# A change to a kernel

A Trainium2 kernel in raw Bass. Each change is traced through the code before it is run; then its result is given, and at the end why.

## The inputs

From the reference program:

~~~python
kernel_name = 'mk_adaln_ffn_d1_seqx_r8_5de5d0'
~~~

The reference program's inputs, by name, type and shape:

~~~text
x: float32 [32, 32, 256]
cond_2048: float32 [32, 256]
L0_cond_ada_w: float32 [256, 1536]
L0_cond_ada_b: float32 [1536]
L0_cond_qkv_w: float32 [256, 6144]
L0_cond_qkv_b: float32 [6144]
L0_cond_out_w: float32 [2048, 256]
L0_cond_out_b: float32 [256]
L0_cond_ffn_w1: float32 [256, 1024]
L0_cond_ffn_b1: float32 [1024]
L0_cond_ffn_w2: float32 [1024, 256]
L0_cond_ffn_b2: float32 [256]
L0_ffn_w1: float32 [1024, 256]
L0_ffn_g1: float32 [256]
L0_ffn_w2: float32 [1024, 256]
L0_ffn_g2: float32 [256]
L0_ffn_w3: float32 [256, 1024]
L0_ffn_g3: float32 [1024]
~~~

## The kernel

This version passes the check below. Parts that the changes do not touch are left out, as marked.

~~~python
from contextlib import ExitStack
import concourse.bass as bass
from concourse import mybir
F32 = mybir.dt.float32
F32R = mybir.dt.float32r
BF16 = mybir.dt.bfloat16
ALU = mybir.AluOpType
ACT = mybir.ActivationFunctionType
AX = mybir.AxisListType
P = 128
LN_EPS = 1e-6
RMS_EPS = 1e-8
QUANT_FLOOR = 1e-4
ROUND = 1.5 * 2.0 ** 23
ATANH_HALF = 0.5493061443340549
TERN_ORDER = (2, 0, 1)
FFN_STEPS = 30
class Count:
    def __init__(self, sem, start=0):
        self.sem, self.start, self.n = sem, start, 0
    def up(self, instruction):
        instruction.then_inc(self.sem, 1)
        self.n += 1
        return self.start + self.n
def adaln_bitffn(nc, x, cond, ada_w, ada_b, qkv_w, qkv_b, out_w, out_b, ffn_w1, ffn_b1, ffn_w2, ffn_b2,
                 w1, g1, w2, g2, w3, g3, out):
    NB, TB, D = x.shape
    T = NB * TB
    NT = T // P
    KD = D // P
    INNER = out_w.shape[0]
    DH = P
    H = INNER // DH
    HG = 4
    NG = H // HG
    GC = HG * DH
    MLP = ffn_w1.shape[1]
    MT = MLP // P
    BPT = P // TB
    SM_SCALE = float(DH) ** -0.5
    QT = 2 * P
    NQ = T // QT
    QB = QT // TB
    NPROJ = HG + 2
    HALVES = 2
    HW = GC // HALVES
    MC = MLP // 2
# ... lines 48 to 52 left out
    ffn1_d = ffn_w1.rearrange("(k p) c -> p k c", p=P)
    ffn2_d = ffn_w2.rearrange("(m p) c -> p m c", p=P)
    tern_d = [w1.rearrange("(n p) d -> p n d", p=P), w2.rearrange("(n p) d -> p n d", p=P),
              w3.rearrange("(n p) h -> p n h", p=P)]
    gate_rows_d = nc.dram_tensor("gate_rows_scratch", (NB, 2 * D), F32, kind="Internal").ap()
    gate_tiles_d = gate_rows_d.rearrange("(t j) c -> j t c", j=BPT)
    def row(ap1d, n=P):
        return ap1d.rearrange("(a c) -> a c", a=1).broadcast_to([n, ap1d.shape[0]])
    with ExitStack() as ctx:
        def sb(name, shape, dt=F32):
            return ctx.enter_context(nc.sbuf_tensor(name, shape, dt))
        def sem(name):
            return ctx.enter_context(nc.semaphore(name))
# ... lines 66 to 69 left out
        NBIAS = 6 * KD + 3 * H + MT
# ... lines 71 to 78 left out
        CH = 2 * KD * HW
        VW = KD * GC
        SLOT = HALVES * CH
# ... lines 82 to 87 left out
        f1_hi = sb("f1_hi", [P, KD, MLP], F32R)
        f1_lo = sb("f1_lo", [P, KD, MLP], F32R)
# ... lines 90 to 108 left out
        w12t = sb("w12t", [P, 2, KD, MLP], BF16)
        w3t = sb("w3t", [P, MT, D], BF16)
# ... lines 111 to 117 left out
        ratio = sb("ratio", [P, 3, 2])
        alpha = sb("alpha", [P, 3])
# ... lines 120 to 139 left out
        TW = MLP * KD
        work = sb("work", [P, 2 * TW + HG * D])
        bf_work = sb("bf_work", [P, 8 * D])
# ... lines 143 to 150 left out
        sq_dump = work[:, 2 * TW + 3 * D:2 * TW + 4 * D]
        q_bf = bf_work[:, 0:2 * D].bitcast(BF16).rearrange("p (s i d) -> p s i d", s=2, i=2)
        qt_bf = bf_work[:, 2 * D:4 * D].bitcast(BF16).rearrange("p (s j t) -> p s j t", s=2, j=2 * KD)
        hq_bf = bf_work[:, 4 * D:6 * D].bitcast(BF16)
        hqt_bf = bf_work[:, 6 * D:8 * D].bitcast(BF16).rearrange("p (m t) -> p m t", m=MT)
        hsq_dump = work[:, TW + MLP:TW + MLP + 2 * D].bitcast(BF16)
        w12_early = w12t[:, :, :, :].rearrange("p i k m -> p (i k m)").bitcast(F32)
        ada_w_sb = work[:, 0:KD * 6 * D].rearrange("p (k c) -> p k c", k=KD)
        tern_stage = [work[:, 0:TW], work[:, TW:2 * TW], w12_early]
        f1_stage, f2_stage = work[:, TW:2 * TW], work[:, 0:TW]
        xn = bf_work[:, 0:4 * D].rearrange("p (s d) -> p s d", s=4)
        bv_rep = xa[:, :, :].rearrange("p a b -> p (a b)").rearrange("p (h d) -> p h d", h=HG)
        gate_rows = gate1[0:NB, :, :].rearrange("p a b -> p (a b)")
        gate_bias = gate2[0:NB, :, :].rearrange("p a b -> p (a b)")
        tern = [bf_work[:, 4 * D:8 * D].bitcast(BF16), tern_b[:, :]]
        abs_dump = tern_b[:, :]
        cond_rows = scores[0:NB, :, :, :].rearrange("p a b c -> p (a b c)")
        bias_rows = v_sb[0:NBIAS, 0, 0:P]
        bank = [ctx.enter_context(nc.psum_tensor(f"bank{i}", [P, 512], F32)) for i in range(8)]
# ... lines 170 to 172 left out
        wide_bank = bank[5:7]
        turn_bank = bank[7]
# ... lines 175 to 180 left out
        ada1_in = sem("ada1_in")
        ada2_in = sem("ada2_in")
        gate_bias_in = sem("gate_bias_in")
        rows_in = sem("rows_in")
        x_in = [sem(f"x_in{i}") for i in range(NQ)]
        qkw_in = [sem(f"qkw_in{c}") for c in range(HALVES)]
        vw_in = sem("vw_in")
        wo_in = sem("wo_in")
        tern_in = [sem(f"tern_in{i}") for i in range(3)]
        f1_in = sem("f1_in")
        f2_in = sem("f2_in")
        gates_out = sem("gates_out")
        gate1_in = sem("gate1_in")
        gate2_in = sem("gate2_in")
        turned0 = sem("turned0")
        cols_made = sem("cols_made")
        ada_mm = sem("ada_mm")
        ada_made = sem("ada_made")
        gate_mm = sem("gate_mm")
# ... lines 200 to 205 left out
        x_turned = sem("x_turned")
# ... lines 207 to 215 left out
        f1_hi_made = sem("f1_hi_made")
        f1_lo_made = sem("f1_lo_made")
# ... lines 218 to 222 left out
        tern_ready = sem("tern_ready")
        tern_turned = sem("tern_turned")
        tern_kept = sem("tern_kept")
        ratio_ready = sem("ratio_ready")
        ln_done = sem("ln_done")
        bv_ready = sem("bv_ready")
        bv_mm = sem("bv_mm")
# ... lines 230 to 287 left out
        def _(sp):
            def load_qk(hg, c):
                for s in range(2):
                    c0 = s * INNER + hg * GC + c * HW
                    sp.dma_start(w_stage[:, c * CH + s * KD * HW:c * CH + (s + 1) * KD * HW].rearrange(
                        "p (k c) -> p k c", k=KD), qkvw_d[:, :, c0:c0 + HW]).then_inc(qkw_in[c], 16)
            def load_v(hg):
                c0 = 2 * INNER + hg * GC
                sp.dma_start(w_stage[:, SLOT:].rearrange("p (k c) -> p k c", k=KD),
                             qkvw_d[:, :, c0:c0 + GC]).then_inc(vw_in, 16)
            def load_next_qk(u, hg):
                for c in range(HALVES):
                    sp.wait_ge(qk_hi, HALVES * u + c + 1)
                    sp.wait_ge(qk_lo, HALVES * u + c + 1)
                    load_qk((hg + 1) % NG, c)
            def load_next_v(u, hg):
                sp.wait_ge(vw_hi, u + 1)
                sp.wait_ge(vw_lo, u + 1)
                load_v((hg + 1) % NG)
            def load_wo(hg):
                sp.dma_start(wo_stage[:, :, :], wo_d[:, hg * HG:(hg + 1) * HG, :]).then_inc(wo_in, 16)
            def load_next_wo(u, hg):
                sp.wait_ge(wo_hi_made, u + 1)
                sp.wait_ge(wo_lo_made, u + 1)
                load_wo((hg + 1) % NG)
            def load_gate(dst, i, Q, done):
                for j in range(BPT):
                    sp.dma_start(dst[j * TB:(j + 1) * TB, :, :],
                                 gate_tiles_d[j, bass.ds(2 * Q, 2), i * D:(i + 1) * D].unsqueeze(0).broadcast_to(
                                     [TB, 2, D])).then_inc(done, 16)
# ... lines 318 to 336 left out
            for dst, src in ((out_b_row[:, :], out_b), (b2_row[:, :], ffn_b2), (g12_row[:, 0, :], g1),
                             (g12_row[:, 1, :], g2), (g3_row[:, :], g3)):
                sp.dma_start(dst, row(src)).then_inc(rows_in, 16)
            sp.wait_ge(gate_mm, 1)
            sp.dma_start(tern_stage[0], tern_d[0]).then_inc(tern_in[0], 16)
            load_next_qk(1, 1)
            load_next_v(1, 1)
            sp.wait_ge(bv_mm, 1)
            load_next_wo(0, 0)
            sp.dma_start(tern_stage[1], tern_d[1]).then_inc(tern_in[1], 16)
            sp.wait_ge(gate_rows_made, 1)
            sp.dma_start(gate_rows_d, gate_rows).then_inc(gates_out, 16)
            sp.wait_ge(gates_out, 16)
            load_gate(gate1, 0, 0, gate1_in)
            load_gate(gate2, 1, 0, gate2_in)
            load_next_qk(2, 2)
            load_next_v(2, 2)
            sp.wait_ge(bv_mm, 2)
            load_next_wo(1, 1)
            sp.wait_ge(tern_ready, 2)
            sp.dma_start(f2_stage.rearrange("p (m c) -> p m c", m=MT), ffn2_d).then_inc(f2_in, 16)
            load_next_qk(3, 3)
            sp.wait_ge(bv_mm, 3)
            load_next_wo(2, 2)
            load_next_v(3, 3)
            sp.wait_ge(tern_ready, 3)
            sp.dma_start(f1_stage.rearrange("p (k c) -> p k c", k=KD), ffn1_d).then_inc(f1_in, 16)
            def store(b, t):
                sp.wait_ge(out_ready, 2 * b + t + 1)
                sp.dma_start(out_d[:, bass.ds(2 * b + t, 1), :], xin[:, bass.ds(2 * b + t, 1), :]).then_inc(out_sent, 16)
            sp.wait_ge(bv_mm, NG)
            with sp.Fori(0, NQ - 1) as g:
                Q = g + 1
                for hg in range(NG):
                    load_next_qk(NG * Q + hg, hg)
                    if hg == 1:
# ... lines 373 to 384 left out
        def _(pe):
            def passes(pairs):
                return [(a, c) for a, b, c, d in pairs] + [(a, d) for a, b, c, d in pairs] + \
                       [(b, c) for a, b, c, d in pairs]
            def three_pass(dst, pairs, start=True, stop=True):
                seq = passes(pairs)
                for i, (l, r) in enumerate(seq):
                    mm = pe.matmul(dst, l, r, start=start and i == 0, stop=stop and i == len(seq) - 1)
                return mm
            def qk_unit(u, h, first=False):
                c, r = h // (HG // HALVES), h % (HG // HALVES)
                if r == 0:
                    pe.wait_ge(qk_hi, HALVES * u + c + 1)
                    pe.wait_ge(qk_lo, HALVES * u + c + 1)
                if h >= 2:
                    pe.wait_ge(qk_kept, 2 * HG * u + 2 * (h - 1))
                elif not first:
                    pe.wait_ge(v_kept, 2 * u - 1 + h)
                for s in range(2):
                    cols = [slice(c * CH + (s * KD + k) * HW + r * P, c * CH + (s * KD + k) * HW + (r + 1) * P)
                            for k in range(KD)]
                    mm = three_pass(proj_bank[h % 2][:, s * QT:(s + 1) * QT],
                                    [(w_hi[:, cols[k]], w_lo[:, cols[k]], x1_hi[:, k, :], x1_lo[:, k, :])
                                     for k in range(KD)])
                mm.then_inc(projected, 1)
            def x1_wait(Q):
                pe.wait_ge(x1_hi_made, Q + 1)
                pe.wait_ge(x1_lo_made, Q + 1)
            def v_unit(u, t):
                if t == 0:
                    pe.wait_ge(vw_hi, u + 1)
                    pe.wait_ge(vw_lo, u + 1)
                pe.wait_ge(qk_kept, 2 * HG * u + 2 * HG - 2 + 2 * t)
                tok = slice(t * P, (t + 1) * P)
                cols = [slice(SLOT + k * GC, SLOT + (k + 1) * GC) for k in range(KD)]
                three_pass(proj_bank[t][:, :],
                           [(x1_hi[:, k, tok], x1_lo[:, k, tok], w_hi[:, cols[k]], w_lo[:, cols[k]])
                            for k in range(KD)]).then_inc(projected, 1)
            def score(u, t, first=False):
                pe.wait_ge(qk_kept, 2 * HG * (u + 1))
                if not first:
                    pe.wait_ge(at_lo_made, 2 * u - 1 + t)
                tok = slice(t * P, (t + 1) * P)
                for h in range(HG):
                    mm = pe.matmul(att_bank[t][:, h * P:(h + 1) * P], q_t[:, h, tok], k_t[:, h, tok],
                                   start=True, stop=True)
                mm.then_inc(scored, 1)
            def attend(u, t):
                pe.wait_ge(v_kept, 2 * u + t + 1)
                pe.wait_ge(probs_turned, BPT * (2 * u + t + 1))
                for h in range(HG):
                    mm = pe.matmul(att_bank[t][:, h * P:(h + 1) * P], v_sb[:, t, h * P:(h + 1) * P],
                                   probs_t[:, t, h, :], start=True, stop=True)
                mm.then_inc(attended, 1)
            def out_proj(u, t, hg):
                if t == 0:
                    pe.wait_ge(wo_hi_made, u + 1)
                    pe.wait_ge(wo_lo_made, u + 1)
                pe.wait_ge(at_hi_made, 2 * u + t + 1)
                pe.wait_ge(at_lo_made, 2 * u + t + 1)
                three_pass(out_bank[:, t * D:(t + 1) * D],
                           [(at_hi[:, t, h, :], at_lo[:, t, h, :], wo_hi[:, h, :], wo_lo[:, h, :])
                            for h in range(HG)], start=(hg == 0 and t == 0),
                           stop=(hg == NG - 1 and t == 1)).then_inc(out_mm, 1)
            pe.wait_ge(ident_made, 2)
            pe.wait_ge(cond_in, 16)
# ... lines 451 to 453 left out
            def ada_cols(dst, first):
                for j in range(2 * KD):
                    for k in range(KD):
                        c0 = first + j * P
                        mm = pe.matmul(dst[:, j * NB:(j + 1) * NB], ada_w_sb[:, k, c0:c0 + P], cond_t[:, k, :],
                                       start=(k == 0), stop=(k == KD - 1))
                mm.then_inc(ada_mm, 1)
            def x_turn(i):
                pe.wait_ge(xn_ready, 2 * (i + 1))
                if i >= 2:
                    pe.wait_ge(x1_ready, i - 1)
                dst = (turn_bank, wide_bank[0])[i % 2]
                for k in range(KD):
                    for j in range(2):
                        mm = pe.transpose(dst[:, k * QT + j * P:k * QT + (j + 1) * P],
                                          xn[:, 2 * (i % 2) + j, k * P:(k + 1) * P], ident[:, :])
                mm.then_inc(x_turned, 1)
            pe.wait_ge(cols_made, 1)
            pe.wait_ge(ada1_in, 16)
# ... lines 473 to 476 left out
            def gates():
                pe.wait_ge(ada_made, 2)
                for j, c0 in enumerate((2 * D, 5 * D)):
                    for k in range(KD):
                        mm = pe.matmul(side[0:NB, j * D:(j + 1) * D], cond_t[:, k, :], ada_w_sb[:, k, c0:c0 + D],
                                       start=(k == 0), stop=(k == KD - 1))
                mm.then_inc(gate_mm, 1)
            def bv_product(hg):
                pe.wait_ge(bv_ready, hg + 1)
                pe.wait_ge(wo_in, 16 * (hg + 1))
                if hg == 0:
                    pe.wait_ge(gate_rows_made, 1)
                elif hg == 2:
                    pe.wait_ge(abs_read, 1)
                else:
                    pe.wait_ge(bv_added, hg)
                for h in range(HG):
                    mm = pe.matmul(side[:, 0:D], bv_rep[:, h, :], wo_stage[:, h, :],
                                   start=(h == 0), stop=(h == HG - 1))
                mm.then_inc(bv_mm, 1)
            def tern_totals():
                pe.wait_ge(abs_ready, 3)
                pe.wait_ge(bv_added, 2)
                pe.matmul(side[:, 0:3], ones[:, :], abs_sum[:, :], start=True, stop=True).then_inc(abs_total, 1)
            def tern_turn(p):
                pe.wait_ge(tern_ready, p + 1)
                if p == 0:
                    pe.wait_ge(x1_ready, NQ)
                else:
                    pe.wait_ge(tern_kept, 2 * p)
                for b in range(2):
                    dst = (wide_bank[0], turn_bank)[b][:, :].bitcast(BF16)
                    for m in range(MT):
                        c0 = b * MLP + m * P if TERN_ORDER[p] == 2 else m * D + b * P
                        src = tern[p % 2][:, c0:c0 + P]
                        mm = pe.transpose(dst[:, m * P:(m + 1) * P], src, ident_bf[:, :])
                    mm.then_inc(tern_turned, 1)
            x_turn(0)
            x1_wait(0)
            for hg in range(NG):
                for h in range(HG):
                    qk_unit(hg, h, first=(hg == 0))
                if hg == 0:
                    x_turn(1)
                v_unit(hg, 0)
                if hg >= 1:
                    for t in range(2):
                        attend(hg - 1, t)
                v_unit(hg, 1)
                if hg == 0:
                    pe.wait_ge(ada2_in, 16)
                    ada_cols(side, 3 * D)
                else:
                    if hg < 3:
                        x_turn(hg + 1)
                    else:
                        tern_turn(1)
                    for t in range(2):
                        out_proj(hg - 1, t, hg - 1)
                    bv_product(hg)
                for t in range(2):
                    score(hg, t, first=(hg == 0))
                if hg == 0:
                    gates()
                    bv_product(0)
                elif hg == 1:
                    tern_totals()
                elif hg == 2:
                    tern_turn(0)
                else:
                    tern_turn(2)
            def x2_turn(b):
                pe.wait_ge(xn2_ready, 2 * b + 2)
                for k in range(KD):
                    for j in range(2):
                        mm = pe.transpose(turn_bank[:, k * QT + j * P:k * QT + (j + 1) * P],
                                          xn2[:, j, k * P:(k + 1) * P], ident[:, :])
                mm.then_inc(x2_turned, 1)
            def ffn1(b):
                pe.wait_ge(f1_lo_made, KD)
                pe.wait_ge(x2_hi_made, b + 1)
                pe.wait_ge(x2_lo_made, b + 1)
# ... lines 559 to 568 left out
            def ffn2(b, t):
                pe.wait_ge(h_hi_made, (MT // 2) * (b + 1))
                pe.wait_ge(h_lo_made, (MT // 2) * (b + 1))
                pe.wait_ge(f2_lo_made, 2)
                pe.wait_ge(x2_scaled, b + 1)
                tok = slice(t * P, (t + 1) * P)
                three_pass(ffn2_bank[t][:, 0:D],
                           [(h_hi[:, m, tok], h_lo[:, m, tok], f2_hi[:, m, :], f2_lo[:, m, :])
                            for m in range(MT)]).then_inc(ffn2_mm, 1)
            def q_turn(b, t):
                pe.wait_ge(q_ready, 2 * b + t + 1)
                pe.wait_ge(ffn2_read, 2 * b + 2)
                if t == 1:
                    pe.wait_ge(q_kept, 2 * b + 1)
                dst = turn_bank[:, t * D:(t + 1) * D].bitcast(BF16)
                for i in range(2):
                    for k in range(KD):
                        mm = pe.transpose(dst[:, (i * KD + k) * P:(i * KD + k + 1) * P],
                                          q_bf[:, t, i, k * P:(k + 1) * P], ident_bf[:, :])
                mm.then_inc(q_turned, 1)
            def z_product(b, t, c):
                if c == 0:
                    pe.wait_ge(q_kept, 2 * b + t + 1)
                if t + c > 0:
                    pe.wait_ge(h_ready, 4 * b + 2 * t + c)
                for i in range(2):
                    for k in range(KD):
                        mm = pe.matmul(wide_bank[i][:, :], qt_bf[:, t, i * KD + k, :], w12t[:, i, k, c * MC:(c + 1) * MC],
                                       start=(k == 0), stop=(k == KD - 1))
                mm.then_inc(z_mm, 1)
            def hq_turn(b, t):
                pe.wait_ge(hq_ready, 2 * b + t + 1)
                if t == 0:
                    pe.wait_ge(q_kept, 2 * b + 2)
                else:
                    pe.wait_ge(hq_kept, 2 * b + 1)
                dst = turn_bank[:, :].bitcast(BF16)
                for m in range(MT):
                    mm = pe.transpose(dst[:, m * P:(m + 1) * P], hq_bf[:, m * P:(m + 1) * P], ident_bf[:, :])
                mm.then_inc(hq_turned, 1)
            def last_product(b, t):
                pe.wait_ge(hq_kept, 2 * b + t + 1)
                pe.wait_ge(h_ready, 4 * b + 4)
                for m in range(MT):
                    mm = pe.matmul(wide_bank[t][:, 0:D], hqt_bf[:, m, :], w3t[:, m, :],
                                   start=(m == 0), stop=(m == MT - 1))
                mm.then_inc(last_mm, 1)
# ... lines 616 to 691 left out
        def _(dve):
            own = Count(startup_steps)
            def after(n):
                dve.wait_ge(startup_steps, n)
            dve.wait_ge(ident_made, 2)
            dve.tensor_copy(ident_bf[:, :], ident[:, :]).then_inc(ident_bf_made, 1)
            def x_stats(i):
                dve.wait_ge(x_in[i], 16)
                for t in (2 * i, 2 * i + 1):
                    n = own.up(dve.bn_stats(bn[:, t, :], xin[:, t, :]))
                for t in (2 * i, 2 * i + 1):
                    after(n)
                    n = own.up(dve.bn_aggr(mv[:, t, :], bn[:, t, :]))
                after(n)
                dve.tensor_scalar(var_eps[:, 2 * i:2 * i + 2], mv[:, 2 * i:2 * i + 2, 1], LN_EPS, None,
                                  ALU.add).then_inc(var_ready, 1)
            def x_norm(i):
                dve.wait_ge(rstd_ready, i + 1)
                if i >= 2:
                    dve.wait_ge(x_turned, i - 1)
                for t in (2 * i, 2 * i + 1):
                    dve.tensor_scalar(xn[:, t % 4, :], xin[:, t, :], mv[:, t, 0:1], rstd[:, t:t + 1], ALU.subtract,
                                      ALU.mult).then_inc(xn_ready, 1)
            def x1_scale(i):
                def cols(j):
                    return ada_t[:, j:j + KD, i * QB:(i + 1) * QB].unsqueeze(3).broadcast_to([P, KD, QB, TB])
                dve.wait_ge(x_turned, i + 1)
                place = (i - 1) % NQ
                d4 = x1[:, :, place * QT:(place + 1) * QT].rearrange("p k (b t) -> p k b t", b=QB)
                s4 = (turn_bank, wide_bank[0])[i % 2][:, :].rearrange("p (k b t) -> p k b t", k=KD, b=QB)
                n = own.up(dve.tensor_tensor(d4, s4, cols(KD), ALU.mult))
                after(n)
                dve.tensor_tensor(d4, d4, cols(0), ALU.add).then_inc(x1_ready, 1)
            def x1_split(Q, place):
                src = x1[:, :, bass.ds(place * QT, QT)]
                dve.tensor_copy(x1_hi[:, :, :], src).then_inc(x1_hi_made, 1)
                dve.wait_ge(x1_hi_made, Q + 1)
                dve.tensor_tensor(x1_lo[:, :, :], src, x1_hi[:, :, :].bitcast(F32), ALU.subtract).then_inc(x1_lo_made, 1)
            def ada_columns(i, src):
                dve.wait_ge(ada_mm, i + 1)
                dst = ada_t[:, 2 * KD * i:2 * KD * (i + 1), :]
                first = 3 * KD * i
                n = own.up(dve.tensor_tensor(
                    dst, src[:, 0:2 * KD * NB].rearrange("p (j b) -> p j b", j=2 * KD),
                    bias_cols[:, first:first + 2 * KD].unsqueeze(2).broadcast_to([P, 2 * KD, NB]), ALU.add))
                after(n)
                dve.tensor_scalar(dst[:, KD:, :], dst[:, KD:, :], 1.0, None, ALU.add).then_inc(ada_made, 1)
            def split_qk(u, c, first=False):
                s = slice(c * CH, (c + 1) * CH)
                dve.wait_ge(qkw_in[c], 32 * (u + 1))
                if not first:
                    dve.wait_ge(projected, NPROJ * (u - 1) + 2 * (c + 1))
                dve.tensor_copy(w_hi[:, s], w_stage[:, s]).then_inc(qk_hi, 1)
            def split_v(u, first=False):
                dve.wait_ge(vw_in, 16 * (u + 1))
                if not first:
                    dve.wait_ge(projected, NPROJ * u)
                dve.tensor_copy(w_hi[:, SLOT:], w_stage[:, SLOT:]).then_inc(vw_hi, 1)
            def split_wo(u, first=False):
                dve.wait_ge(wo_in, 16 * (u + 1))
                if not first:
                    dve.wait_ge(out_mm, 2 * u)
                dve.tensor_copy(wo_hi[:, :, :], wo_stage[:, :, :]).then_inc(wo_hi_made, 1)
            def bv_columns(hg):
                c0 = QKVB + 2 * H + hg * HG
                if hg >= 1:
                    dve.wait_ge(bv_mm, hg)
                dve.tensor_copy(bv_rep, bias_cols[:, c0:c0 + HG].unsqueeze(2).broadcast_to([P, HG, P])).then_inc(
                    bv_ready, 1)
            def bv_add(hg):
                dve.wait_ge(bv_mm, hg + 1)
                if hg == 0:
                    dve.wait_ge(rows_in, 16 * 5)
                else:
                    dve.wait_ge(bv_added, hg)
                dve.tensor_tensor(out_b_row[:, :], out_b_row[:, :], wide_bank[1][:, 0:D], ALU.add).then_inc(bv_added, 1)
            def tern_thresholds():
                dve.wait_ge(abs_total, 1)
                dve.tensor_scalar(abs_mean[:, :], wide_bank[1][:, 0:3], 1.0 / (MLP * D), None, ALU.mult).then_inc(abs_read, 1)
                dve.wait_ge(abs_read, 1)
                for j, sign in enumerate((ATANH_HALF, -ATANH_HALF)):
# ... lines 773 to 779 left out
                after(n)
                dve.tensor_tensor(ratio[:, :, 0], ratio[:, :, 0], ratio[:, :, 1], ALU.mult).then_inc(ratio_ready, 1)
            def tern_make(p):
                i, dst = TERN_ORDER[p], tern[p % 2]
                if p >= 2:
                    dve.wait_ge(tern_turned, 2 * (p - 1))
                n = own.up(dve.tensor_scalar(dst, tern_stage[i], thr[:, i, 1:2], None, ALU.is_lt))
                after(n)
                dve.scalar_tensor_tensor(dst, tern_stage[i], thr[:, i, 0:1], dst, ALU.is_gt,
                                         ALU.subtract).then_inc(tern_ready, 1)
            def tern_keep(p):
                i = TERN_ORDER[p]
                for b in range(2):
                    dve.wait_ge(tern_turned, 2 * p + b + 1)
                    src = (wide_bank[0], turn_bank)[b][:, :].bitcast(BF16)
                    if i < 2:
                        ins = dve.tensor_copy(w12t[:, i, b, :], src)
                    else:
                        ins = dve.tensor_copy(w3t[:, :, b * P:(b + 1) * P], src.rearrange("p (m c) -> p m c", m=MT))
                    ins.then_inc(tern_kept, 1)
            def keep_v(u, t, first=False):
                dve.wait_ge(projected, NPROJ * u + HG + t + 1)
                if not first:
                    dve.wait_ge(attended, 2 * u - 1 + t)
                dve.tensor_copy(v_sb[:, t, :], proj_bank[t][:, :]).then_inc(v_kept, 1)
            def softmax_shift(u, t):
                sc = scores[:, t, :, :]
                dve.wait_ge(gathered, BPT * (2 * u + t + 1))
                dve.tensor_reduce(row_max[:, t, :], sc, AX.X, ALU.max).then_inc(max_ready, 1)
                dve.wait_ge(max_ready, 2 * u + t + 1)
                dve.tensor_tensor(sc, sc, row_max[:, t, :].unsqueeze(2).broadcast_to([P, HG, TB]),
                                  ALU.subtract).then_inc(shifted, 1)
            def softmax_norm(u, t):
                sc = scores[:, t, :, :]
# ... lines 814 to 821 left out
                for j in range(BPT):
                    r = slice(j * TB, (j + 1) * TB)
                    dve.transpose(probs_t[r, t, :, r], sc[r, :, :]).then_inc(probs_turned, 1)
            def softmax(u):
                for t in range(2):
                    softmax_shift(u, t)
                for t in range(2):
                    softmax_norm(u, t)
            def at_low(u, t):
                dve.wait_ge(at_hi_made, 2 * u + t + 1)
                dve.tensor_tensor(at_lo[:, t, :, :], att_bank[t][:, :].rearrange("p (h c) -> p h c", h=HG),
                                  at_hi[:, t, :, :].bitcast(F32), ALU.subtract).then_inc(at_lo_made, 1)
            dve.wait_ge(turned0, 1)
            dve.tensor_copy(cond_t[:, :, :].rearrange("p k b -> p (k b)"),
# ... lines 836 to 864 left out
            dve.wait_ge(gate_bias_in, 32)
            dve.tensor_tensor(gate_rows, wide_bank[1][0:NB, :], gate_bias, ALU.add).then_inc(gate_rows_made, 1)
            softmax(0)
            x_norm(2)
# ... lines 869 to 886 left out
                at_low(1, t)
            for t in range(2):
                keep_v(2, t)
            bv_columns(2)
            split_v(3)
            x1_scale(3)
            split_wo(2)
            tern_make(0)
            bv_add(2)
            tern_make(1)
            softmax(2)
            for c in range(HALVES):
                split_qk(4, c)
            for t in range(2):
                at_low(2, t)
            tern_keep(0)
            for t in range(2):
                keep_v(3, t)
            bv_columns(3)
            split_v(4)
            dve.wait_ge(projected, NPROJ * NG)
            dve.wait_ge(x1_ready, NQ)
            x1_split(1, 0)
            split_wo(3)
            tern_make(2)
            tern_keep(1)
            bv_add(3)
            tern_keep(2)
            dve.wait_ge(bv_added, NG)
            maxima = [None, None]
            def ffn_after(n):
                dve.wait_ge(ffn_steps, n)
            def residual(b, steps):
                dve.wait_ge(gate1_in, 16 * BPT * (b + 1))
                dve.wait_ge(out_mm, 2 * NG * (b + 1))
                for t in range(2):
                    dve.tensor_tensor(xa[:, t, :], out_bank[:, t * D:(t + 1) * D], out_b_row[:, :], ALU.add).then_inc(
# ... lines 924 to 938 left out
            def x2_norm(b, t):
                dve.wait_ge(rstd2_ready, 2 * b + t + 1)
                dve.tensor_scalar(xn2[:, t, :], xa[:, t, :], mv[:, t, 0:1], rstd[:, t:t + 1], ALU.subtract,
                                  ALU.mult).then_inc(xn2_ready, 1)
            def x2_scale(b):
                dve.wait_ge(x2_turned, b + 1)
                def cols(j):
                    return ada_t[:, 2 * KD + j:3 * KD + j, bass.ds(b * QB, QB)].unsqueeze(3).broadcast_to([P, KD, QB, TB])
                d4 = x2.rearrange("p k (b t) -> p k b t", b=QB)
                s4 = turn_bank[:, :].rearrange("p (k b t) -> p k b t", k=KD, b=QB)
                dve.tensor_tensor(d4, s4, cols(KD), ALU.mult).then_inc(x2_scaled, 1)
                dve.wait_ge(x2_scaled, b + 1)
                dve.tensor_tensor(d4, d4, cols(0), ALU.add).then_inc(x2_ready, 1)
            def x2_low(b):
                dve.wait_ge(x2_hi_made, b + 1)
                dve.tensor_tensor(x2_lo[:, :, :], x2, x2_hi[:, :, :].bitcast(F32), ALU.subtract).then_inc(x2_lo_made, 1)
            def h_high(b, j):
                dve.wait_ge(gelu_done, MT * b + 2 * j + 2)
                dve.tensor_copy(h_hi[:, 2 * j:2 * j + 2, :], hf[:, 2 * j:2 * j + 2, :]).then_inc(h_hi_made, 1)
            def ffn_residual(b, t, steps):
                if t == 0:
                    dve.wait_ge(gate2_in, 16 * BPT * (b + 1))
                dve.wait_ge(ffn2_mm, 2 * b + t + 1)
                dve.tensor_tensor(ffn_tmp, ffn2_bank[t][:, 0:D], b2_row[:, :], ALU.add).then_inc(ffn2_read, 1)
                dve.wait_ge(ffn2_read, 2 * b + t + 1)
                dve.tensor_tensor(ffn_tmp, ffn_tmp, gate2[:, t, :], ALU.mult).then_inc(gate2_read, 1)
                dve.wait_ge(gate2_read, 2 * b + t + 1)
                dve.tensor_tensor(xa[:, t, :], xa[:, t, :], ffn_tmp, ALU.add).then_inc(xc_ready, 1)
                dve.wait_ge(xc_ready, 2 * b + t + 1)
            def quantise_max(b, t, steps):
                xc = xa[:, t, :]
                n = steps.up(dve.tensor_tensor(xg[:, t], xc.unsqueeze(1).broadcast_to([P, 2, D]), g12_row[:, :, :],
                                               ALU.mult))
                ffn_after(n)
                maxima[t] = steps.up(dve.tensor_reduce(amax[:, t, :], xg[:, t], AX.X, ALU.max, apply_absolute_value=True))
                dve.wait_ge(sq_ready, 2 * b + t + 1)
                dve.tensor_scalar(mean_sq[:, t:t + 1], sq_sum[:, t:t + 1], 1.0 / D, RMS_EPS, ALU.mult,
                                  ALU.add).then_inc(ms_ready, 1)
            def quantise_round(b, t, steps):
# ... lines 978 to 984 left out
                n = steps.up(dve.tensor_scalar(qscale[:, t, :], qrec[:, t, :], rms[:, t:t + 1], 127.0, ALU.mult,
                                               ALU.mult))
                dve.wait_ge(ln_done, 1)
                steps.up(dve.scalar_tensor_tensor(deq[:, t, :], qmax[:, t, :], 0.5 / 127.0, alpha[:, 0:2], ALU.mult,
                                                  ALU.mult))
# ... lines 990 to 993 left out
            def hidden(b, t, c):
                cols = slice(c * MC, (c + 1) * MC)
                dve.wait_ge(silu_done, 4 * b + 2 * t + c + 1)
                dve.scalar_tensor_tensor(h_sb[:, t, cols], wide_bank[1][:, :], deq[:, t, 1:2], swish[:, cols],
                                         ALU.mult, ALU.mult).then_inc(h_ready, 1)
            def hidden_max(b, t, steps):
                h = h_sb[:, t, :]
                dve.wait_ge(h_ready, 4 * b + 2 * t + 2)
                dve.wait_ge(hsq_ready, 2 * b + t + 1)
                dve.tensor_scalar(hmean_sq[:, t:t + 1], hsq_sum[:, t:t + 1], 1.0 / MLP, RMS_EPS, ALU.mult,
                                  ALU.add).then_inc(hms_ready, 1)
                n = steps.up(dve.tensor_tensor(h, h, g3_row[:, :], ALU.mult))
                ffn_after(n)
                maxima[t] = steps.up(dve.tensor_reduce(hamax[:, t:t + 1], h, AX.X, ALU.max, apply_absolute_value=True))
# ... lines 1008 to 1022 left out
            def output(b, t, steps):
                tile = xin[:, bass.ds(2 * b + t, 1), :]
                dve.wait_ge(last_mm, 2 * b + t + 1)
                dve.scalar_tensor_tensor(tile, wide_bank[t][:, 0:D].unsqueeze(1), hdeq[:, t:t + 1], tile,
                                         ALU.mult, ALU.add).then_inc(out_ready, 1)
            with dve.Fori(0, NQ - 1) as g:
# ... lines 1029 to 1091 left out
                for t in range(2):
                    keep_v(u + 3, t)
                dve.wait_ge(projected, NPROJ * (u + NG))
                x1_split(g + 2, g + 1)
                output(g, 0, steps)
# ... lines 1097 to 1129 left out
        def _(act):
            def keep_qk(u, hg, h):
                act.wait_ge(projected, NPROJ * u + h + 1)
                for s, dst in enumerate((q_t, k_t)):
                    c = QKVB + s * H + hg * HG + h
                    act.activation(dst[:, h, :], proj_bank[h % 2][:, s * QT:(s + 1) * QT], ACT.Identity,
                                   bias=bias_cols[:, c:c + 1]).then_inc(qk_kept, 1)
            def gather(u, t):
                act.wait_ge(scored, 2 * u + t + 1)
                src = att_bank[t][:, :].rearrange("p (h c) -> p h c", h=HG)
                for j in range(BPT):
                    r = slice(j * TB, (j + 1) * TB)
                    act.copy(scores[r, t, :, :], src[r, :, r]).then_inc(gathered, 1)
            def exponent(u, t):
                act.wait_ge(shifted, 2 * u + t + 1)
                act.activation(scores[:, t, :, :], scores[:, t, :, :], ACT.Exp, scale=SM_SCALE).then_inc(exp_done, 1)
            def at_high(u, t):
                act.wait_ge(attended, 2 * u + t + 1)
                act.copy(at_hi[:, t, :, :], att_bank[t][:, :].rearrange("p (h c) -> p h c", h=HG)).then_inc(at_hi_made, 1)
            def keep_and_exponent(u, hg):
                keep_qk(u, hg, 0)
                exponent(u - 1, 0)
                keep_qk(u, hg, 1)
                exponent(u - 1, 1)
                keep_qk(u, hg, 2)
                keep_qk(u, hg, 3)
            def tern_abs(p):
                i = TERN_ORDER[p]
                act.wait_ge(tern_in[i], 16)
                if p >= 1:
                    act.wait_ge(abs_ready, p)
                act.activation(abs_dump, tern_stage[i], ACT.Abs, accum_out=abs_sum[:, i:i + 1]).then_inc(abs_ready, 1)
            act.wait_ge(cols_made, 2)
            for h in range(HG):
                keep_qk(0, 0, h)
            tern_abs(0)
            for t in range(2):
                gather(0, t)
            for hg in range(1, NG):
                keep_and_exponent(hg, hg)
                for t in range(2):
                    at_high(hg - 1, t)
                if hg == 1:
                    tern_abs(1)
                    tern_abs(2)
                for t in range(2):
                    gather(hg, t)
            act.wait_ge(ratio_ready, 1)
            act.activation(alpha[:, :], ratio[:, :, 0], ACT.Ln).then_inc(ln_done, 1)
            act.wait_ge(f2_in, 16)
            for j in range(2):
                m = slice(j * MT // 2, (j + 1) * MT // 2)
                act.copy(f2_hi[:, m, :], f2_stage.rearrange("p (m c) -> p m c", m=MT)[:, m, :]).then_inc(f2_hi_made, 1)
            act.wait_ge(f1_in, 16)
            for k in range(KD):
                act.copy(f1_hi[:, k, :], f1_stage[:, k * MLP:(k + 1) * MLP]).then_inc(f1_hi_made, 1)
            def x2_high(b):
                act.wait_ge(x2_ready, b + 1)
                act.copy(x2_hi[:, :, :], x2).then_inc(x2_hi_made, 1)
            def gelu(b):
                act.wait_ge(f2_lo_made, 2)
                for m in range(MT):
                    act.wait_ge(ffn1_mm, (MT // 2) * b + m // 2 + 1)
                    act.activation(hf[:, m, :], wide_bank[m // 2 % 2][:, (m % 2) * QT:(m % 2 + 1) * QT], ACT.Gelu,
                                   bias=bias_cols[:, B1 + m:B1 + m + 1]).then_inc(gelu_done, 1)
            def square(b, t):
                act.wait_ge(xc_ready, 2 * b + t + 1)
                if t == 1:
                    act.wait_ge(sq_ready, 2 * b + 1)
                act.activation(sq_dump, xa[:, t, :], ACT.Square, accum_out=sq_sum[:, t:t + 1]).then_inc(sq_ready, 1)
            def convert(b, t):
                act.wait_ge(q_rounded, 2 * (2 * b + t + 1))
                act.activation(q_bf[:, t], xg[:, t], ACT.Copy, bias=-ROUND).then_inc(q_ready, 1)
            def keep_q(b, t):
                act.wait_ge(q_turned, 2 * b + t + 1)
                act.copy(qt_bf[:, t, :, :], turn_bank[:, t * D:(t + 1) * D].bitcast(BF16).rearrange(
                    "p (j t) -> p j t", j=2 * KD)).then_inc(q_kept, 1)
            def silu(b, t, c):
                act.wait_ge(z_mm, 4 * b + 2 * t + c + 1)
                if t == 1:
                    act.wait_ge(h_ready, 4 * b + c + 1)
                act.activation(swish[:, c * MC:(c + 1) * MC], wide_bank[0][:, :], ACT.Silu,
                               scale=deq[:, t, 0:1]).then_inc(silu_done, 1)
            def square_hidden(b, t):
                act.wait_ge(h_ready, 4 * b + 2 * t + 2)
                act.wait_ge(q_ready, 2 * b + 2)
                if t == 1:
                    act.wait_ge(hsq_ready, 2 * b + 1)
                act.activation(hsq_dump, h_sb[:, t, :], ACT.Square, accum_out=hsq_sum[:, t:t + 1]).then_inc(hsq_ready, 1)
            def convert_hidden(b, t):
                act.wait_ge(hq_rounded, 2 * b + t + 1)
                if t == 1:
                    act.wait_ge(hq_turned, 2 * b + 1)
                act.activation(hq_bf, h_sb[:, t, :], ACT.Copy, bias=-ROUND).then_inc(hq_ready, 1)
            def keep_hq(b, t):
                act.wait_ge(hq_turned, 2 * b + t + 1)
                if t == 1:
                    act.wait_ge(last_mm, 2 * b + 1)
                act.copy(hqt_bf, turn_bank[:, :].bitcast(BF16).rearrange("p (m t) -> p m t", m=MT)).then_inc(hq_kept, 1)
            with act.Fori(0, NQ - 1) as g:
                u = NG * (g + 1)
# ... lines 1231 to 1300 left out
        def _(pool):
            pool.memset(ident[:, :], 0.0).then_inc(ident_made, 1)
            pool.wait_ge(ident_made, 1)
            pool.affine_select(out=ident[:, :], in_=ident[:, :], compare_op=ALU.not_equal, fill=1.0, base=0,
                               pattern=[[-1, P]], channel_multiplier=1).then_inc(ident_made, 1)
            pool.memset(minus_half[:, :], -0.5).then_inc(const_made, 1)
            pool.memset(ones[:, :], 1.0).then_inc(const_made, 1)
            pool.memset(probs_t[:, :, :, :].rearrange("p a b c -> p (a b c)"), 0.0).then_inc(probs_zeroed, 1)
            pool.wait_ge(const_made, 2)
            def inv_sqrt(dst, src, made):
                pool.tensor_tensor(dst, src, minus_half[:, 0:src.shape[1]], ALU.pow).then_inc(made, 1)
            def x_rstd(i):
                pool.wait_ge(var_ready, i + 1)
                inv_sqrt(rstd[:, 2 * i:2 * i + 2], var_eps[:, 2 * i:2 * i + 2], rstd_ready)
            def low_half(u, c):
                s = slice(c * CH, (c + 1) * CH)
                pool.wait_ge(qk_hi, HALVES * u + c + 1)
                pool.tensor_tensor(w_lo[:, s], w_stage[:, s], w_hi[:, s].bitcast(F32), ALU.subtract).then_inc(qk_lo, 1)
            def low_qk(u):
                for c in range(HALVES):
                    low_half(u, c)
            def low_v(u):
                pool.wait_ge(vw_hi, u + 1)
                pool.tensor_tensor(w_lo[:, SLOT:], w_stage[:, SLOT:], w_hi[:, SLOT:].bitcast(F32),
                                   ALU.subtract).then_inc(vw_lo, 1)
            def low_wo(u):
                pool.wait_ge(wo_hi_made, u + 1)
                pool.tensor_tensor(wo_lo[:, :, :], wo_stage[:, :, :], wo_hi[:, :, :].bitcast(F32),
                                   ALU.subtract).then_inc(wo_lo_made, 1)
            x_rstd(0)
            low_qk(0)
            x_rstd(1)
            low_v(0)
            low_qk(1)
            low_v(1)
            low_wo(0)
            x_rstd(2)
            x_rstd(3)
            for u in range(1, NG):
                low_qk(u + 1)
                low_v(u + 1)
                low_wo(u)
            for j in range(2):
                m = slice(j * MT // 2, (j + 1) * MT // 2)
                pool.wait_ge(f2_hi_made, j + 1)
                pool.tensor_tensor(f2_lo[:, m, :], f2_stage.rearrange("p (m c) -> p m c", m=MT)[:, m, :],
                                   f2_hi[:, m, :].bitcast(F32), ALU.subtract).then_inc(f2_lo_made, 1)
            for k in range(KD):
                pool.wait_ge(f1_hi_made, k + 1)
                pool.tensor_tensor(f1_lo[:, k, :], f1_stage[:, k * MLP:(k + 1) * MLP], f1_hi[:, k, :].bitcast(F32),
                                   ALU.subtract).then_inc(f1_lo_made, 1)
            def x2_rstd(b):
                for t in range(2):
                    pool.wait_ge(var2_ready, 2 * b + t + 1)
                    inv_sqrt(rstd[:, t:t + 1], var_eps[:, t:t + 1], rstd2_ready)
            def h_low(b):
                for j in range(MT // 2):
                    m = slice(2 * j, 2 * j + 2)
                    pool.wait_ge(h_hi_made, (MT // 2) * b + j + 1)
                    pool.tensor_tensor(h_lo[:, m, :], hf[:, m, :], h_hi[:, m, :].bitcast(F32),
                                       ALU.subtract).then_inc(h_lo_made, 1)
            def rms_of(b, t):
                pool.wait_ge(ms_ready, 2 * b + t + 1)
                inv_sqrt(rms[:, t:t + 1], mean_sq[:, t:t + 1], rms_ready)
            def hidden_rms(b, t):
                pool.wait_ge(hms_ready, 2 * b + t + 1)
                inv_sqrt(hrms[:, t:t + 1], hmean_sq[:, t:t + 1], hrms_ready)
            with pool.Fori(0, NQ - 1) as g:
# ... lines 1369 to 1395 left out
_INS = ["x", "cond_2048", "L0_cond_ada_w", "L0_cond_ada_b", "L0_cond_qkv_w", "L0_cond_qkv_b", "L0_cond_out_w",
        "L0_cond_out_b", "L0_cond_ffn_w1", "L0_cond_ffn_b1", "L0_cond_ffn_w2", "L0_cond_ffn_b2", "L0_ffn_w1",
        "L0_ffn_g1", "L0_ffn_w2", "L0_ffn_g2", "L0_ffn_w3", "L0_ffn_g3"]
_OUT = ((32, 32, 256), "float32")
def kernel(**inputs):
# ... lines 1401 to 1405 left out
    for name in _INS:
        a = np.ascontiguousarray(inputs[name])
        arrays[f"in_{name}"] = a
        args.append(nc.dram_tensor(f"in_{name}", a.shape, mybir.dt.from_np(a.dtype), kind="ExternalInput").ap())
    shape, dtype = _OUT
    args.append(nc.dram_tensor("out_0", shape, mybir.dt.from_np(np.dtype(dtype)), kind="ExternalOutput").ap())
# ... lines 1412 to 1415 left out
~~~

## The check

Each version is built for the chip and then run in the instruction-level simulator with its race detector on. The run must end, and the outputs must be finite and agree with the reference within bounds. A version can fail by a data race, a semaphore race, a deadlock, NaN or inf, wrong values, a read of memory that it has not written, or a refusal by the build. The simulator fills memory that was never written with NaN and refuses most reads of bytes that still belong to an earlier tile. The race detector takes semaphore waits and drains, with what follows from them, as order. Queue order serves between TensorE's matmuls and transposes, except in the row-tile case below; on another engine it does not order a compute instruction's write after an earlier compute instruction's read, whatever the distance. It also counts as data races, when nothing orders them, two engines on one PSUM bank and 32-partition quadrant, reads included; two matmuls from different row tiles of one tiling mode into one bank and quadrant; and two Pool instructions in which different Q7 cores both read or both write the same 16 partitions, the cores being counted from each operand's start partition. A wait on an engine's compute instruction covers its earlier compute instructions. Most reads of SBUF or PSUM bytes last written under another tensor's name are refused, padding included.

## Change 1, to the kernel above

~~~diff
--- before.py
+++ after.py
@@ -157,7 +157,8 @@
         w12_early = w12t[:, :, :, :].rearrange("p i k m -> p (i k m)").bitcast(F32)
         ada_w_sb = work[:, 0:KD * 6 * D].rearrange("p (k c) -> p k c", k=KD)
         tern_stage = [work[:, 0:TW], work[:, TW:2 * TW], w12_early]
-        f1_stage, f2_stage = work[:, TW:2 * TW], work[:, 0:TW]
+        f1_stage = (work[:, 2 * TW:2 * TW + MLP], bf_work[:, 0:MLP])
+        f2_stage = work[:, 0:TW]
         xn = bf_work[:, 0:4 * D].rearrange("p (s d) -> p s d", s=4)
         bv_rep = xa[:, :, :].rearrange("p a b -> p (a b)").rearrange("p (h d) -> p h d", h=HG)
         gate_rows = gate1[0:NB, :, :].rearrange("p a b -> p (a b)")
@@ -349,18 +350,17 @@
             sp.wait_ge(gates_out, 16)
             load_gate(gate1, 0, 0, gate1_in)
             load_gate(gate2, 1, 0, gate2_in)
+            sp.dma_start(f1_stage[0], ffn1_d[:, 0, :]).then_inc(f1_in, 16)
             load_next_qk(2, 2)
             load_next_v(2, 2)
-            sp.wait_ge(bv_mm, 2)
-            load_next_wo(1, 1)
+            sp.wait_ge(bv_mm, 3)
+            load_next_wo(2, 2)
+            sp.wait_ge(x_turned, NQ)
+            sp.dma_start(f1_stage[1], ffn1_d[:, 1, :]).then_inc(f1_in, 16)
+            load_next_qk(3, 3)
             sp.wait_ge(tern_ready, 2)
             sp.dma_start(f2_stage.rearrange("p (m c) -> p m c", m=MT), ffn2_d).then_inc(f2_in, 16)
-            load_next_qk(3, 3)
-            sp.wait_ge(bv_mm, 3)
-            load_next_wo(2, 2)
             load_next_v(3, 3)
-            sp.wait_ge(tern_ready, 3)
-            sp.dma_start(f1_stage.rearrange("p (k c) -> p k c", k=KD), ffn1_d).then_inc(f1_in, 16)
             def store(b, t):
                 sp.wait_ge(out_ready, 2 * b + t + 1)
                 sp.dma_start(out_d[:, bass.ds(2 * b + t, 1), :], xin[:, bass.ds(2 * b + t, 1), :]).then_inc(out_sent, 16)
@@ -518,7 +518,11 @@
                     qk_unit(hg, h, first=(hg == 0))
                 if hg == 0:
                     x_turn(1)
+                if hg == 1:
+                    bv_product(0)
                 v_unit(hg, 0)
+                if hg == 3:
+                    tern_turn(0)
                 if hg >= 1:
                     for t in range(2):
                         attend(hg - 1, t)
@@ -538,12 +542,9 @@
                     score(hg, t, first=(hg == 0))
                 if hg == 0:
                     gates()
-                    bv_product(0)
                 elif hg == 1:
                     tern_totals()
-                elif hg == 2:
-                    tern_turn(0)
-                else:
+                elif hg == 3:
                     tern_turn(2)
             def x2_turn(b):
                 pe.wait_ge(xn2_ready, 2 * b + 2)
@@ -787,16 +788,6 @@
                 after(n)
                 dve.scalar_tensor_tensor(dst, tern_stage[i], thr[:, i, 0:1], dst, ALU.is_gt,
                                          ALU.subtract).then_inc(tern_ready, 1)
-            def tern_keep(p):
-                i = TERN_ORDER[p]
-                for b in range(2):
-                    dve.wait_ge(tern_turned, 2 * p + b + 1)
-                    src = (wide_bank[0], turn_bank)[b][:, :].bitcast(BF16)
-                    if i < 2:
-                        ins = dve.tensor_copy(w12t[:, i, b, :], src)
-                    else:
-                        ins = dve.tensor_copy(w3t[:, :, b * P:(b + 1) * P], src.rearrange("p (m c) -> p m c", m=MT))
-                    ins.then_inc(tern_kept, 1)
             def keep_v(u, t, first=False):
                 dve.wait_ge(projected, NPROJ * u + HG + t + 1)
                 if not first:
@@ -893,13 +884,12 @@
             split_wo(2)
             tern_make(0)
             bv_add(2)
+            softmax(2)
             tern_make(1)
-            softmax(2)
             for c in range(HALVES):
                 split_qk(4, c)
             for t in range(2):
                 at_low(2, t)
-            tern_keep(0)
             for t in range(2):
                 keep_v(3, t)
             bv_columns(3)
@@ -908,10 +898,8 @@
             dve.wait_ge(x1_ready, NQ)
             x1_split(1, 0)
             split_wo(3)
+            bv_add(3)
             tern_make(2)
-            tern_keep(1)
-            bv_add(3)
-            tern_keep(2)
             dve.wait_ge(bv_added, NG)
             maxima = [None, None]
             def ffn_after(n):
@@ -1165,24 +1153,47 @@
             tern_abs(0)
             for t in range(2):
                 gather(0, t)
-            for hg in range(1, NG):
-                keep_and_exponent(hg, hg)
-                for t in range(2):
-                    at_high(hg - 1, t)
-                if hg == 1:
-                    tern_abs(1)
-                    tern_abs(2)
-                for t in range(2):
-                    gather(hg, t)
-            act.wait_ge(ratio_ready, 1)
-            act.activation(alpha[:, :], ratio[:, :, 0], ACT.Ln).then_inc(ln_done, 1)
+            def tern_keep(p):
+                i = TERN_ORDER[p]
+                for b in range(2):
+                    act.wait_ge(tern_turned, 2 * p + b + 1)
+                    src = (wide_bank[0], turn_bank)[b][:, :].bitcast(BF16)
+                    if i < 2:
+                        ins = act.copy(w12t[:, i, b, :], src)
+                    else:
+                        ins = act.copy(w3t[:, :, b * P:(b + 1) * P], src.rearrange("p (m c) -> p m c", m=MT))
+                    ins.then_inc(tern_kept, 1)
+            def high_f1(k):
+                act.wait_ge(f1_in, 16 * (k + 1))
+                act.copy(f1_hi[:, k, :], f1_stage[k]).then_inc(f1_hi_made, 1)
+            keep_and_exponent(1, 1)
+            for t in range(2):
+                at_high(0, t)
+            tern_abs(1)
+            tern_abs(2)
+            for t in range(2):
+                gather(1, t)
+            keep_and_exponent(2, 2)
+            for t in range(2):
+                at_high(1, t)
+            high_f1(0)
+            for t in range(2):
+                gather(2, t)
+            keep_and_exponent(3, 3)
+            tern_keep(0)
+            for t in range(2):
+                at_high(2, t)
+            high_f1(1)
+            tern_keep(1)
             act.wait_ge(f2_in, 16)
             for j in range(2):
                 m = slice(j * MT // 2, (j + 1) * MT // 2)
                 act.copy(f2_hi[:, m, :], f2_stage.rearrange("p (m c) -> p m c", m=MT)[:, m, :]).then_inc(f2_hi_made, 1)
-            act.wait_ge(f1_in, 16)
-            for k in range(KD):
-                act.copy(f1_hi[:, k, :], f1_stage[:, k * MLP:(k + 1) * MLP]).then_inc(f1_hi_made, 1)
+            for t in range(2):
+                gather(3, t)
+            act.wait_ge(ratio_ready, 1)
+            act.activation(alpha[:, :], ratio[:, :, 0], ACT.Ln).then_inc(ln_done, 1)
+            tern_keep(2)
             def x2_high(b):
                 act.wait_ge(x2_ready, b + 1)
                 act.copy(x2_hi[:, :, :], x2).then_inc(x2_hi_made, 1)
@@ -1327,6 +1338,10 @@
                 pool.wait_ge(wo_hi_made, u + 1)
                 pool.tensor_tensor(wo_lo[:, :, :], wo_stage[:, :, :], wo_hi[:, :, :].bitcast(F32),
                                    ALU.subtract).then_inc(wo_lo_made, 1)
+            def low_f1(k):
+                pool.wait_ge(f1_hi_made, k + 1)
+                pool.tensor_tensor(f1_lo[:, k, :], f1_stage[k], f1_hi[:, k, :].bitcast(F32),
+                                   ALU.subtract).then_inc(f1_lo_made, 1)
             x_rstd(0)
             low_qk(0)
             x_rstd(1)
@@ -1340,15 +1355,13 @@
                 low_qk(u + 1)
                 low_v(u + 1)
                 low_wo(u)
+                if u >= 2:
+                    low_f1(u - 2)
             for j in range(2):
                 m = slice(j * MT // 2, (j + 1) * MT // 2)
                 pool.wait_ge(f2_hi_made, j + 1)
                 pool.tensor_tensor(f2_lo[:, m, :], f2_stage.rearrange("p (m c) -> p m c", m=MT)[:, m, :],
                                    f2_hi[:, m, :].bitcast(F32), ALU.subtract).then_inc(f2_lo_made, 1)
-            for k in range(KD):
-                pool.wait_ge(f1_hi_made, k + 1)
-                pool.tensor_tensor(f1_lo[:, k, :], f1_stage[:, k * MLP:(k + 1) * MLP], f1_hi[:, k, :].bitcast(F32),
-                                   ALU.subtract).then_inc(f1_lo_made, 1)
             def x2_rstd(b):
                 for t in range(2):
                     pool.wait_ge(var2_ready, 2 * b + t + 1)
~~~

### Trace

1. Hunks in the diff's order.
 - Aliases: `f1_stage` becomes two pieces, `work[:, 2*TW:2*TW+MLP]` and `bf_work[:, 0:MLP]`; `f2_stage` stays `work[:, 0:TW]`.
 - SP: two `f1_in` DMAs; `load_next_qk(3, 3)` and `load_next_wo(2, 2)` move up; the pair `wait_ge(bv_mm, 2)` / `load_next_wo(1, 1)` goes; `wait_ge(tern_ready, 3)` goes; a wait on `x_turned` enters.
 - PE: `bv_product(0)` moves to hg 1 before `v_unit`; `tern_turn(0)` moves to hg 3 after `v_unit(3, 0)`.
 - DVE: `tern_keep` goes; `softmax(2)` now precedes `tern_make(1)`; `bv_add(3)` precedes `tern_make(2)`.
 - ACT: unrolled loop, `tern_keep`, `high_f1`, later `gather(3, t)` and `Ln`.
 - Pool: `low_f1(u - 2)` for u 2 and 3; the old f1 loop goes.

2. Sizes. `hqt_bf` views 2*D fp32 words as MT*P bf16, so MLP = 4D. The output shape gives D = 256, T = 1024, hence KD = 2, MLP = 1024, TW = 2048, NQ = 4. `f1_stage[0]` is `work` 4096 to 5119, inside the allocated 2*TW + HG*D = 5120. `f1_stage[1]` is `bf_work` 0 to 1023, which is exactly `xn`. Each piece has MLP columns, as does `ffn1_d[:, k, :]`. Shapes match.

3. Does the second f1 DMA overwrite `xn` while it is read? The last readers are the transposes of `x_turn(3)`, which raise `x_turned` to 4, and SP has `sp.wait_ge(x_turned, NQ)` before the DMA. Closed. For `f1_stage[0]`, `ada_w_sb` covers 0 to 3071 and the tern stages 0 to 4095, so neither meets it. The aliases of lines 143 to 150 are left out; the printed users of that end of `work`, such as `sq_dump`, belong to the FFN.

4. f2 staging: the DMA into `work[:, 0:TW]` follows `sp.wait_ge(tern_ready, 2)`. `TERN_ORDER` is (2, 0, 1), so `tern_make(1)` is the reader of `tern_stage[0]`, and it raises `tern_ready` to 2. ACT's `tern_abs` read of that stage precedes `abs_total`, which the thresholds need. Closed.

5. PE hunk, `bv_product(0)` at hg 1. It waits on `bv_ready` 1, `wo_in` 16 and `gate_rows_made` 1. Reaching it needs the four `qk_unit(1, h)`, whose later ones wait on `qk_kept`; ACT's `keep_and_exponent(1, 1)` waits on `shifted`, raised by `softmax(0)`. Can DVE wait on `bv_mm` 1 before `softmax(0)`? `bv_product(0)` already needed `gate_rows_made`, and `softmax(0)` is printed immediately after that increment. The remaining DVE order, lines 869 to 886, is left out. On printed lines no cycle appears here. SP's `wait_ge(bv_mm, 1)` then passes and `load_next_wo(0, 0)` issues.

6. Bank use there: `side` is read by DVE as `wide_bank[1]`, and the gate sum read is covered by `gate_rows_made`. `bv_product(1)` waits `bv_added` 1. No collision on that bank between engines is left open.

7. Now the wo counts. `load_wo` is one DMA of +16 on `wo_in` into the single buffer `wo_stage`. `load_next_wo(u, hg)` waits `wo_hi_made` and `wo_lo_made` at u+1, then loads group (hg+1) % NG. Before the change the startup had the first group (its line lies in the omitted 318 to 336), then `load_next_wo(0, 0)` for group 1, `(1, 1)` for group 2 and `(2, 2)` for group 3: 16, 32, 48, 64. One earlier load fits `split_wo(0)` at 16 and `load_next_wo(0, 0)` loading group 1.

8. After the change, where does `load_next_wo(1, 1)` stand? The SP hunk deletes it with its wait, and no added line brings it back; the hunk's 17 new lines are all printed. Startup therefore has groups 0, 1 and then, after `sp.wait_ge(bv_mm, 3)`, `load_next_wo(2, 2)`. Before that wait `wo_in` reaches 32 and no more.

9. Who raises `bv_mm` to 3? Only `bv_product`, once per group: 1 at hg 1, 2 also at hg 1, 3 from `bv_product(2)` at hg 2. That one has `pe.wait_ge(wo_in, 16 * (hg + 1))`, which is 48. SP needs `bv_mm` 3 to issue the DMA that would give 48; PE needs 48 to give `bv_mm` 3. Each waits for the other.

10. Could another DMA supply the missing 16? SP's program is sequential, so the loop's later loads lie behind the blocked wait. A second startup load in the omitted lines would have had to overwrite group 0 in the one `wo_stage`, and would have shifted every `split_wo(u)` count of the passing code. The unchanged omitted lines give one.

11. Is the block reached? At hg 1, `out_proj(0)`, `bv_product(1)` (needs 32) and `score(1)` have their inputs. `tern_totals` needs `abs_ready` 3 and `bv_added` 2; `tern_stage[1]` is loaded right after `load_next_wo(0, 0)`, so ACT's `tern_abs` calls proceed. At hg 2 PE runs `x_turn(3)` and `out_proj(1, ...)`, whose `wo_hi_made` 2 comes from `split_wo(1)` at 32. Then `bv_product(2)` stops. DVE stops as well, at `split_wo(2)`, which waits `wo_in` 48 and stands before `tern_make(0)`.

12. The even numbering is broken too: `load_next_wo(2, 2)` waits `wo_hi_made` 3, from `split_wo(2)`, which also needs `wo_in` 48. So SP would be stuck even without the `bv_mm` wait.

13. Remaining places, briefly. `tern_keep` on ACT copies BF16 views of PSUM to SBUF; the Trainium skill's page "PSUM — Partial Sum Buffer" says ScalarE may read any dtype there, so the move is legal. `tern_turn(1)` waits `tern_kept` 2, which ACT gives after `keep_and_exponent(3, 3)`; its exponents need only `softmax_shift(2)`, which precedes `tern_make(1)`. `tern_keep(1)` writes `w12t` where `w12_early` was staged; its last reader `tern_make(0)` is ordered through `tern_ready` 1 and the transposes. `low_f1(0)` reads after `f1_hi_made` 1 and `high_f1(0)` after `f1_in` 16. These would close if the run got that far.

14. The certain fault is the missing group-2 load: SP at `bv_mm` 3, PE at `wo_in` 48 and DVE at `wo_in` 48 wait in a ring on every schedule. No data race was found among the accesses met before it. The forecast is a deadlock.

Verdict before the run: it deadlocks (chance of passing: 2 in 100).

### Result

The version deadlocked.

~~~text
DeadlockException: Deadlock detected!
simulate(): machine quiescent with 26 timeline(s) still parked — deadlock:
  core 0 I-130: parked on SemWait { wait: SyncWait { sync_type: semaphore, id: 159, ant_name: Some("bv_mm"), wait_mode: sem_ge_imm, wait_value: Some(3), wait_reg: None }, receive_overhead_ns: 0 }
  core 0 I-2232: parked on SemWait { wait: SyncWait { sync_type: semaphore, id: 116, ant_name: Some("wo_in"), wait_mode: sem_ge_imm, wait_value: Some(48), wait_reg: None }, receive_overhead_ns: 11 }
  core 0 I-3153: parked on SemWait { wait: SyncWait { sync_type: semaphore, id: 165, ant_name: Some("scored"), wait_mode: sem_ge_imm, wait_value: Some(5), wait_reg: None }, receive_overhead_ns: 8 }
[cut]
~~~

## Trying a fix

Steps 8, 9 and 11 found it: I-130's `bv_mm` 3 and I-2232's `wo_in` 48 lack the deleted group-2 load; I-3153's `scored` 5 follows. The message is cut. Restoring its pair cures this. Separately, a wait for `f1_in` 16 is added before the second f1 DMA.

~~~diff
--- before.py
+++ after.py
@@ -354,7 +354,10 @@
             load_next_qk(2, 2)
             load_next_v(2, 2)
+            sp.wait_ge(bv_mm, 2)
+            load_next_wo(1, 1)
             sp.wait_ge(bv_mm, 3)
             load_next_wo(2, 2)
             sp.wait_ge(x_turned, NQ)
+            sp.wait_ge(f1_in, 16)
             sp.dma_start(f1_stage[1], ffn1_d[:, 1, :]).then_inc(f1_in, 16)
             load_next_qk(3, 3)
~~~

The restored load brings `wo_in` to 48 after `bv_product(1)` has read group 1, and `load_next_wo(2, 2)` then brings 64. The added `f1_in` wait follows a DMA already issued, so it closes no ring, and it orders the second increment after the first. The printed ACT, PE and DVE orders appear to close. Left-out lines 869 to 886, the aliases in `work` and the loop bodies remain the risk. A pass is more likely than not. Chance of passing: 80 in 100.

The patched version passed the check.

The pass confirms that the restored `load_next_wo(1, 1)` ends the deadlock; the patched version was not run on a chip. The patch cures the fault and keeps the rest of the change. No run tested the added `sp.wait_ge(f1_in, 16)` alone, so its need is not shown. One semaphore per piece, as `tern_in` has, would serve as well.

## Why change 1 failed

The rule comes from the code: a wait passes only once its increments have arrived, and here they lay behind the wait itself. The deleted pair protected these lines before the change. A chip would hang too (not run): the Trainium skill's page "Debugging Trainium Hangs" lists unsatisfiable semaphore waits as a cause.

The trace in hindsight. Steps 8 and 9 decided it.

In the failing version both f1 DMAs raise one `f1_in`. The Trainium skill's page "DMA: Bandwidth & Descriptors" warns of two DMAs in flight on one semaphore. The failing run did not exercise this: SP stopped before it issued the second f1 DMA. The patched version has a wait that orders them.

Step 14 is false in one point: DVE is not part of the ring. SP and PE alone form it. DVE raises `bv_ready` 3 in `bv_columns(2)` before it stops at `split_wo(2)`, so it owes `bv_product(2)` nothing and only waits for the load that SP cannot issue.

Steps 7 and 10 infer one first load from left-out lines; the parked `wo_in` wait and the pass with one load restored bear that out. Step 5's doubt about lines 869 to 886 is settled by the pass.

To carry over. When a change moves or removes loads that raise one counted semaphore, list the loads still issued before each wait and compare their sum with every count that the other engines need to release that wait.
